# A change to a kernel

A Trainium2 kernel in raw Bass. Each change is traced through the code before it is run; then its result is given, and at the end why.

## The inputs

The reference program's inputs, by name, type and shape:

~~~text
L0_attn_hidden_states: float32 [4, 256, 512]
L0_attn_Wqkv: float32 [512, 544]
L0_attn_Wo: float32 [512, 512]
L0_ffn_qweight_gu: uint32 [64, 2752]
L0_ffn_qzeros_gu: uint32 [4, 344]
L0_ffn_scales_gu: float32 [4, 2752]
L0_ffn_g_idx_gu: int32 [512]
L0_ffn_qweight_down: uint32 [172, 512]
L0_ffn_qzeros_down: uint32 [10, 64]
L0_ffn_scales_down: float32 [10, 512]
L0_ffn_g_idx_down: int32 [1376]
~~~

## The kernel

This version passes the check below. Parts that the changes do not touch are left out, as marked.

~~~python
from contextlib import ExitStack
import numpy as np
import concourse.bass as bass
from concourse import mybir
F32 = mybir.dt.float32
F32R = mybir.dt.float32r
I32 = mybir.dt.int32
U8 = mybir.dt.uint8
BF16 = mybir.dt.bfloat16
ALU = mybir.AluOpType
ACT = mybir.ActivationFunctionType
AX_X = mybir.AxisListType.X
P = 128
EPS = 1e-5
STEP = 32
def alibi_slopes(n):
    cp2 = 2 ** int(np.floor(np.log2(n)))
    base = 2.0 ** (-2.0 ** (-(np.log2(cp2) - 3)))
    return [float(np.float32(v)) for v in base ** np.arange(1, n + 1, dtype=np.float64)]
class Steps:
    def __init__(self, eng, sem, base=0):
        self.eng, self.sem, self.base, self.n = eng, sem, base, 0
    def did(self, ins):
        ins.then_inc(self.sem, 1)
        self.n += 1
    def wait(self):
        self.eng.wait_ge(self.sem, self.base + self.n)
def macaron_block(nc, x_in, w_qkv, w_o, qw_gu, qz_gu, sc_gu, gi_gu, qw_d, qz_d, sc_d, gi_d, out):
    B, S, D = x_in.shape
    T = B * S
    HD = (w_qkv.shape[1] - D) // 2
    NH = D // HD
    F = qw_d.shape[0] * 8
    G_GU, G_D = sc_gu.shape[0], sc_d.shape[0]
    TT = T // P
    KT = D // P
    NJ = (F + P - 1) // P
    HALF = 4 * P
    NHALF = T // HALF
    SEC = (0, 3, 7, NJ)
    SECW = (SEC[1] * P, (SEC[2] - SEC[1]) * P, F - SEC[2] * P)
# ... lines 42 to 47 stand in the diff
    assert (D, HD, S, TT % 4, NHALF) == (512, 16, 2 * P, 0, 2)
    def jw(j):
        return min(P, F - j * P)
    x_tiles = x_in.rearrange("b (t p) d -> (b t) p d", p=P)
# ... lines 52 to 57 stand in the diff
              for n, w in enumerate(SECW)]
    q_rows = nc.dram_tensor("q_rows", (B, 2, P, KT * S), F32, kind="Internal").ap()
    slope_rows = nc.dram_tensor("slope_rows", (2, HD, NS * S), F32, kind="Internal").ap()
    d_rows = nc.dram_tensor("down_rows", (G_D, D + D // 4), F32, kind="Internal").ap()
    at = [(nc.sbuf_base + 255) // 256 * 256]
    def place(name, shape, dt, size):
        t = nc.alloc_sbuf_tensor_at(name, shape, dt, offset=at[0])
        n = int(np.prod(shape[1:])) * size
        at[0] += (n + 63) // 64 * 64
# ... lines 67 to 72 stand in the diff
    xn = place("xn", [P, 2, D], F32, 4)
    ident = place("ident", [P, P], F32, 4)
    above = place("above", [P, P], F32, 4)
    ident_b = place("ident_b", [P, P], BF16, 2)
    causal = place("causal", [P, P], BF16, 2)
    pid = place("pid", [P, 4], I32, 4)
    pmask = place("pmask", [P, 8], F32, 4)
    kmask = place("kmask", [P, 2], F32, 4)
    slope = place("slope", [P, 2, NS], F32, 4)
    slope_in = place("slope_in", [P, NS], F32, 4)
# ... lines 83 to 92 left out
    dq_at = at[0]
    raw = place("raw", [P, 3, 2 * P], I32, 4)
    raw_d = place("raw_d", [P, 2, D], I32, 4)
    wf = place("wf", [P, 2, D], F32, 4)
    zs = [place(f"zs{n}", [P, KT, 2, w], U8, 1) for n, w in enumerate(SECW)]
    at[0] = max(at[0], dq_at + 4 * (KT * (D + 9 * HD) + KT * D + KT * S))
    ff_at = at[0] = (at[0] + 255) // 256 * 256
# ... lines 100 to 102 left out
    tail_at = at[0]
# ... lines 104 to 106 left out
    top = at[0]
    at[0] = ff_at
    zw = place("zw", [64, WPR], I32, 4)
    zi = place("zi", [64, F], I32, 4)
    z8 = place("z8", [64, F], U8, 1)
    assert at[0] <= tail_at
    at[0] = dq_at
    wqkv = place("wqkv", [P, KT, D + 9 * HD], F32, 4)
    wo = place("wo", [P, KT, D], F32, 4)
    xa = place("xa", [P, KT, S], F32, 4)
    assert at[0] <= ff_at
    at[0] = ff_at
    pt_b = place("pt_b", [P, 4, 2, S], F32, 4)
    at_t = place("at_t", [P, 2, KT, S], F32, 4)
# ... lines 121 to 127 stand in the diff
    two = place("two", [P, 2, S], F32R, 4)
    far_at = tail_at + 2 * KT * 2 * SECW[1] * 4
    assert at[0] <= far_at
    at[0] = far_at
    qp_b = place("qp_b", [P, NS, S], F32R, 4)
    pt_a = place("pt_a", [P, 4, 2, S], F32, 4)
    pt_far = place("pt_far", [P, 4, 2, P], F32, 4)
# ... lines 135 to 140 stand in the diff
    pt = (pt_a, pt_b)
    assert top <= nc.sbuf_usable_end, (top, nc.sbuf_usable_end)
    ctx = ExitStack()
    with ctx:
        bank = [ctx.enter_context(nc.psum_tensor(f"bank{n}", [P, 512], F32)) for n in range(6)]
        wide = ctx.enter_context(nc.psum_tensor("bank6_7", [P, 1024], F32))
        bank += [wide[:, 0:512], wide[:, 512:1024]]
        acc = bank[0:4]
        gate_ps, up_ps = bank[4], bank[5]
        def sem(name):
            return ctx.enter_context(nc.semaphore(name))
# ... lines 152 to 166 left out
        s_ok = [sem(f"scale_rows_in_dram{n}") for n in range(3)]
        z_ok = [sem(f"zero_rows_in_dram{n}") for n in range(3)]
        d_rows_ok = sem("down_rows_in_dram")
        gathered = [sem(f"rows_gathered{n}") for n in range(3)]
        d_gathered = [sem(f"down_rows_gathered{j}") for j in range(NJ)]
        low4_ok = sem("nibble_mask_ready")
        gu_w = sem("gate_up_weight")
        gu_hi = sem("gate_up_hi_ready")
        gu_lo = sem("gate_up_lo_ready")
        d_w = sem("down_weight")
# ... lines 177 to 182 stand in the diff
        xt_hi = sem("xt_hi_ready")
        xt_lo = sem("xt_lo_ready")
        gate_ok = sem("gate_done")
        up_ok = sem("up_done")
        sil_ok = sem("silu_done")
        h_ok = sem("h_done")
        h_hi = sem("h_hi_ready")
        h_lo = sem("h_lo_ready")
        down_ok = sem("down_done")
        sum_ok = sem("token_tile_summed")
# ... lines 193 to 204 left out
        w_zeros = sem("k_weight_gaps_zeroed")
# ... lines 206 to 208 left out
        a_kp = sem("k_rows_ready")
# ... lines 210 to 212 left out
        a_qlo = sem("q_lo_ready")
        q_out = [sem(f"q_rows_in_dram{b}") for b in range(B)]
        q_in = [sem(f"q_rows_placed{b}") for b in range(B)]
        a_s = sem("scores_done")
        a_max = sem("max_ready")
# ... lines 218 to 220 left out
        m_in = [sem(f"max_rows_placed{b}") for b in range(B)]
        a_st = sem("shifted_scores_t_done")
        a_exp = sem("exp_done")
# ... lines 224 to 233 left out
        def tile_no(kind, s, t):
            return {"ffn": 4 * s + t + (8 if s >= 2 else 0), "attn": 8 + 2 * s + t}[kind]
        def jt(s, p):
            return ROWS1[p] if s == 1 else p
        def score_units(b, n):
            first = 2 + n if b == 1 else 4 * n // 3
            count = 1 + (n == 8) if b == 1 else 1 + (n % 3 == 2)
            return [] if b >= B or n > 8 else range(first, first + count)
        def ln_bank(b, t):
            return bank[6 + t] if b == 0 else (bank[7 - t] if b == 1 else bank[t])
        def kv_bank(b):
            return bank[6 + b] if b < 2 else bank[0]
        def q_bank(b, h):
            return bank[6 + h] if b == 0 else (bank[7 - h] if b == 1 else bank[1 - h])
        def out_bank(b, t):
            return bank[6 + t] if b == B - 1 else (bank[1 - t] if b == 0 else bank[t])
        def sums_bank(g):
            return bank[2 + g % 2]
        def normed(b):
            return xa if b == B - 1 else at_t[:, b % 2, :, :]
        def section(j):
            n = 0 if j < SEC[1] else (1 if j < SEC[2] else 2)
            return n, slice((j - SEC[n]) * P, (j - SEC[n]) * P + jw(j))
# ... lines 257 to 264 left out
        def d_weights(part, j):
            return w_d[0:jw(j), j, part, :]
        def tr_bank(s, t):
            return bank[t] if s == 0 else bank[6 + t % 2]
        @block.sync
        def _(sp):
            def load_raw(j):
                if j >= 3:
                    sp.wait_ge(gu_w, j - 2)
                for e in range(2):
                    src = bass.AP(qw_gu.tensor, j * P, [[2 * F, D // 8], [F, 2], [1, jw(j)]])
                    dst = raw[64 * e:64 * e + 64, j % 3, 0:2 * jw(j)].rearrange("p (g n) -> p g n", g=2)
                    sp.dma_start(dst, src).then_inc(raw_in[j % 3], 16)
            def load_raw_d(j):
                if j >= 2:
                    sp.wait_ge(d_w, j - 1)
                src = bass.AP(qw_d.tensor, j * (P // 8) * D, [[D, jw(j) // 8], [0, 8], [1, D]])
# ... lines 282 to 292 left out
            for n in (1, 2):
                cols = z8[0:2 * G_GU, SEC[n] * P:SEC[n] * P + SECW[n]].bitcast(F32)
                sp.dma_start(z_rows[n].rearrange("r (g n) -> (r g) n", g=2), cols).then_inc(z_ok[n], 16)
            sp.wait_ge(z_bytes[2], 1)
            sp.dma_start(d_rows[:, D:D + D // 4], z8[32:32 + G_D, 0:D].bitcast(F32)).then_inc(d_rows_ok, 16)
# ... lines 298 to 307 left out
            qkv_rows = w_qkv.rearrange("(k p) n -> p k n", p=P)
            sp.dma_start(wqkv[:, :, 0:D], qkv_rows[:, :, 0:D]).then_inc(aw_in, 16)
            sp.dma_start(wqkv[:, :, D + 8 * HD:D + 9 * HD], qkv_rows[:, :, D + HD:D + 2 * HD])\
                .then_inc(aw_in, 16)
            for c in (0, 2, 3, 4, 6, 7):
                cols = slice(D + c * HD, D + (c + 1) * HD)
                sp.dma_start(wqkv[:, :, cols], qkv_rows[:, :, D:D + HD]).then_inc(aw_in, 16)
            wo_rows = w_o.rearrange("(m o r) n -> m r o n", m=4, o=NO)
            for m in range(4):
                sp.dma_start(wo[32 * m:32 * m + 32, :, :], wo_rows[m]).then_inc(aw_in, 16)
# ... lines 318 to 323 stand in the diff
            for s in range(2):
                for r, part, rows in ((0, 64 * s, 1), (1, 64 * s + 32, 1), (2, 1, 2), (12, 12, 4)):
# ... lines 326 to 332 stand in the diff
                dst = qp[b][:, :, :].bitcast(F32).rearrange("p h q -> p (h q)")
                for s in range(2):
                    sp.dma_start(dst[64 * s + 16:64 * s + 32, :], slope_rows[s]).then_inc(q_in[b], 16)
            def q_to_dram(b, h):
                sp.wait_ge(a_qhi, 2 * b + h + 1)
                sp.wait_ge(a_qlo, 2 * b + h + 1)
                for part in range(2):
                    sp.dma_start(q_rows[b, part, :, 2 * h * S:2 * (h + 1) * S],
                                 qst[:, part, 2 * h:2 * h + 2, :].bitcast(F32).rearrange("p m q -> p (m q)"))\
                        .then_inc(q_out[b], 16)
            def q_to_rows(b, h):
                sp.wait_ge(q_out[b], 64 if b == 1 else 32 * (h + 1))
                dst = qp[b][:, :, :].bitcast(F32).rearrange("p (o m) q -> p o (m q)", o=NO)
                for s in range(2):
                    for row0, part in ((0, 0), (32, 1), (48, 0)):
                        src = bass.AP(q_rows.tensor, ((2 * b + part) * P + HD * s) * KT * S + 2 * h * S,
                                      [[KT * S, HD], [2 * HD * KT * S, NO], [1, 2 * S]])
                        rows = dst[64 * s + row0:64 * s + row0 + HD, :, 2 * h * S:2 * (h + 1) * S]
                        sp.dma_start(rows, src).then_inc(q_in[b], 16)
# ... lines 352 to 359 left out
            q_to_rows(1, 0)
            q_to_rows(1, 1)
            sp.wait_ge(up_ok, 2 * NJ)
            constant_rows(2)
            for h in range(2):
                q_to_dram(2, h)
                q_to_rows(2, h)
            sp.wait_ge(a_st, 2 * NU)
            constant_rows(3)
            for h in range(2):
# ... lines 370 to 375 stand in the diff
                n, cols = section(j)
# ... lines 377 to 382 stand in the diff
                sp.wait_ge(x_upd, TT + t + 1)
                sp.dma_start(out_tiles[t], x[:, t, :]).then_inc(stored, 16)
            sp.wait_ge(stored, 16 * TT)
        @block.gpsimd
        def _(pool):
            st = Steps(pool, pool_step)
            st.did(nc.gpsimd.iota(pid[:, 0:1], [[0, 1]], base=0, channel_multiplier=1))
            nc.gpsimd.memset(gidx[:, KT + NJ - 1:KT + NJ], 0).then_inc(gi_zeroed, 1)
            nc.gpsimd.memset(low4[:, :], 15).then_inc(low4_ok, 1)
# ... lines 392 to 396 left out
            nc.gpsimd.affine_select(out=ident[:, :], in_=ident[:, :], compare_op=ALU.not_equal, fill=1.0,
                                    base=0, pattern=[[-1, P]], channel_multiplier=1).then_inc(consts, 1)
            nc.gpsimd.affine_select(out=above[:, :], in_=above[:, :], compare_op=ALU.is_ge, fill=-1e30,
                                    base=0, pattern=[[-1, P]], channel_multiplier=1).then_inc(causal_f, 1)
            def groups(cols, count):
                g, neg = gidx[:, cols], gneg[:, cols]
                st.did(nc.gpsimd.tensor_scalar(neg, g, 0.0, float(count), ALU.is_lt, ALU.mult))
                st.wait()
                st.did(nc.gpsimd.tensor_tensor(g, neg, g, ALU.add))
# ... lines 406 to 415 left out
            def gather_down(j):
                row = bass.IndirectOffsetOnAxis(ap=gidx[0:jw(j), KT + j:KT + j + 1], axis=0)
                dst = w_d[0:jw(j), j, :, :].rearrange("p a n -> p (a n)")[:, 0:D + D // 4].bitcast(F32)
                nc.gpsimd.indirect_dma_start(dst, None, d_rows, row).then_inc(d_gathered[j], 16)
            pool.wait_ge(gi_sel, 2)
            groups(slice(0, KT), G_GU)
# ... lines 422 to 429 left out
            groups(slice(KT, KT + NJ), G_D)
# ... lines 431 to 443 left out
            pool.wait_ge(z_ok[2], 16)
            for kt in range(KT):
                gather_scales(2, kt)
                gather_zeros(2, kt)
            gather_down(3)
            for j in range(4, NJ):
                gather_down(j)
            pool.wait_ge(d_lo, NJ)
            pool.wait_ge(gu_lo, NJ)
# ... lines 453 to 469 stand in the diff
                                  allow_small_or_imprecise_dtypes=True))
            pool.wait_ge(masks_ok, 3)
            st.wait()
            far = vp[:, :, :, :, :].rearrange("p b t u d -> p (b t u d)")[:, 0:S]
            st.did(nc.gpsimd.tensor_scalar(far, kconst[:, :], kmask[:, 0:1], kmask[:, 1:2], ALU.is_ge, ALU.mult))
            st.did(nc.gpsimd.tensor_scalar(kconst[:, :], kconst[:, :], pmask[:, 2:3], pmask[:, 3:4], ALU.mult,
                                           ALU.add))
            st.wait()
            nc.gpsimd.tensor_tensor(kconst[:, :], kconst[:, :], far, ALU.add).then_inc(k_base, 1)
            pool.wait_ge(k_base, 1)
            nc.gpsimd.memset(vp[:, :, :, :, :], 1.0).then_inc(v_ones, 1)
            for b in range(B):
                for n in range(NU):
                    o, u = divmod(n, 3)
                    pool.wait_ge(a_exp, 2 * (NU * b + n) + 2)
# ... lines 485 to 488 left out
                    nc.gpsimd.affine_select(out=p, in_=p, compare_op=ALU.is_ge, fill=0.0, base=0,
# ... lines 490 to 492 left out
        def _(act):
# ... lines 494 to 501 left out
            scale_rows(0, slice(0, SECW[0]), slice(0, SECW[0]))
            act.dma_start(zw[32:32 + G_D, 0:D // 8], qz_d).then_inc(zd_in, 16)
# ... lines 504 to 511 left out
            scale_rows(1, slice(0, SECW[1]), slice(SEC[1] * P, SEC[2] * P))
            scale_rows(2, slice(0, SECW[2]), slice(SEC[2] * P, F))
            act.dma_start(d_rows[:, 0:D], sc_d).then_inc(d_rows_ok, 16)
# ... lines 515 to 535 left out
            def h_high(s, p):
                n = NJ * s + p
                act.wait_ge(h_ok, n + 1)
                if n >= 2:
                    act.wait_ge(down_ok, n - 1)
                nc.scalar.copy(hs[0:jw(jt(s, p)), n % 2, 0, :], hf[0:jw(jt(s, p)), n % 2, :]).then_inc(h_hi, 1)
            def x_copy(b, t):
                act.wait_ge(tr_ok, tile_no("attn", b, t) + 1)
                nc.scalar.copy(xa[:, :, t * P:(t + 1) * P],
                               ln_bank(b, t)[:, :].rearrange("p (k n) -> p k n", k=KT)).then_inc(a_xt, 1)
            def k_high(b):
                act.wait_ge(a_kv, b + 1)
# ... lines 548 to 554 stand in the diff
                if b >= 1 and h == 0:
                    act.wait_ge(q_out[b - 1], 64)
                src = q_bank(b, h)[:, :].rearrange("p (m q) -> p m q", m=2)
                nc.scalar.activation(qst[:, 0, 2 * h:2 * h + 2, :], src, ACT.Copy, scale=HD ** -0.5)\
# ... lines 559 to 565 stand in the diff
                act.wait_ge(a_mlo, b + 1)
                act.wait_ge(q_in[b], 16 * 14)
                for s in range(2):
                    for r in range(2):
                        act.dma_start(qp[b][64 * s + 18 + r:64 * s + 19 + r, :, :].bitcast(F32),
                                      two[s:NH:2, r, :].bitcast(F32)).then_inc(m_in[b], 16)
            def exps(b, n):
                o, u = divmod(n, 3)
                g, e = NO * b + o, NU * b + n
                if u < 2 and g >= 2:
# ... lines 576 to 578 left out
                for s in range(2):
                    act.wait_ge(a_st, 2 * e + s + 1)
                    dst = pt[o % 2][:, 2 * u:2 * u + 2, s, :] if u < 2 else pt_far[:, :, s, :]
                    src = bank[4 + s][:, :].rearrange("p (h q) -> p h q", h=2 if u < 2 else 4)
                    nc.scalar.activation(dst, src, ACT.Exp).then_inc(a_exp, 1)
            def even_heads(g):
# ... lines 585 to 587 left out
                for dst, m in ((num, 4), (den, 5)):
                    nc.scalar.activation(dst[:, :], sums_bank(g)[:, 0:S], ACT.Copy, scale=pmask[:, m:m + 1])\
# ... lines 590 to 595 left out
            nc.scalar.copy(z8[32:32 + G_D, 0:D], zi[32:32 + G_D, 0:D]).then_inc(z_bytes[2], 1)
# ... lines 597 to 636 left out
            def between(b, n):
# ... lines 638 to 646 left out
                if n == 9 and b + 1 < B:
                    max_high(b + 1)
                if n == 10 and b + 1 < B:
                    max_to_rows(b + 1)
                if b == B - 1 and n in (8, 10):
                    act.wait_ge(a_st, 2 * NU * (B - 1))
# ... lines 653 to 655 left out
            for b in range(B):
                for n in range(NU):
# ... lines 658 to 664 left out
            even_heads(NO * B - 1)
# ... lines 666 to 675 left out
        def _(dve):
# ... lines 677 to 683 left out
            def rstd_seed(half):
                a, u, y = nwt[:, 0, :], nwt[:, 1, :], rstd[:, 4 * half:4 * half + 4]
                st.wait()
                st.did(nc.vector.tensor_scalar(a, mv[:, 4 * half:4 * half + 4, 1], EPS, None, ALU.add))
# ... lines 688 to 691 left out
                st.did(nc.vector.tensor_scalar(y.bitcast(I32), u.bitcast(I32), -1.0, float(0x5f3759df),
                                               ALU.mult, ALU.add))
                st.did(nc.vector.tensor_scalar(a, a, -0.5, None, ALU.mult))
            def rstd_step(half):
                a, u, y = nwt[:, 0, :], nwt[:, 1, :], rstd[:, 4 * half:4 * half + 4]
                st.wait()
                st.did(nc.vector.tensor_tensor(u, y, y, ALU.mult))
                st.wait()
                st.did(nc.vector.tensor_tensor(u, u, a, ALU.mult))
                st.wait()
                st.did(nc.vector.scalar_tensor_tensor(out=y, in0=u, scalar=1.5, in1=y, op0=ALU.add,
                                                      op1=ALU.mult))
# ... lines 704 to 708 left out
            def xn_tile(n, tile, spread=False):
# ... lines 710 to 715 left out
                nc.vector.tensor_scalar(dst, src, mv[:, tile, 0:1],
                                        rstd[:, tile:tile + 1], ALU.subtract, ALU.mult).then_inc(xn_ok, 1)
# ... lines 718 to 725 left out
            def gu_weight(j):
# ... lines 727 to 740 left out
                nc.vector.tensor_tensor(w, w, gu_weights(0, j).bitcast(F32), ALU.mult).then_inc(gu_w, 1)
# ... lines 742 to 745 left out
            def d_weight(j):
# ... lines 747 to 754 left out
                st.did(nc.vector.scalar_tensor_tensor(out=w, in0=words, scalar=1.0,
                                                      in1=d_weights(1, j).bitcast(U8)[:, 0:D],
                                                      op0=ALU.subtract, op1=ALU.subtract))
                st.wait()
                nc.vector.tensor_tensor(w, w, d_weights(0, j).bitcast(F32), ALU.mult).then_inc(d_w, 1)
# ... lines 760 to 763 left out
            def h_mul(s, p):
# ... lines 765 to 769 left out
                nc.vector.tensor_tensor(hf[0:jw(jt(s, p)), n % 2, :], sil[0:jw(jt(s, p)), n % 2, :],
                                        up_ps[0:jw(jt(s, p)), :], ALU.mult).then_inc(h_ok, 1)
# ... lines 772 to 777 left out
            def ffn_out(s, tiles=range(4)):
                for t in tiles:
                    dve.wait_ge(*((sum_ok, 3 * s + t + 1) if t < 3 else (down_ok, NJ * (s + 1))))
                    r = x[:, 4 * (s % 2) + t, :]
                    nc.vector.scalar_tensor_tensor(out=r, in0=acc[t][:, :], scalar=0.5, in1=r,
                                                   op0=ALU.mult, op1=ALU.add).then_inc(x_upd, 1)
# ... lines 784 to 789 left out
            def unpack(n, rows, lo, hi):
                z = zi[rows, 8 * lo:8 * hi].rearrange("p (w e) -> p w e", e=8)
                for e in range(8):
                    nc.vector.tensor_scalar(z[:, :, e], zw[rows, lo:hi], 4 * e, 15,
# ... lines 794 to 796 left out
            unpack(0, slice(0, 2 * G_GU), 0, SECW[0] // 8)
# ... lines 798 to 800 left out
            for e in range(2):
                rows = slice(64 * e, 64 * e + 64)
                nc.vector.tensor_copy(gidx[rows, 0:KT], graw[rows, e:2 * KT:2]).then_inc(gi_sel, 1)
# ... lines 804 to 816 left out
            unpack(1, slice(0, 2 * G_GU), SECW[0] // 8, F // 8)
            dve.wait_ge(zd_in, 16)
            unpack(2, slice(32, 32 + G_D), 0, D // 8)
# ... lines 820 to 856 left out
            def partition_masks():
# ... lines 858 to 865 left out
                st.did(nc.vector.tensor_copy(pmask[:, 6:7], block))
                st.did(nc.vector.tensor_copy(pmask[:, 7:8], pair))
                st.did(nc.vector.tensor_copy(pmask[:, 5:6], pid[:, 3:4]))
                st.wait()
                for col, src, value in ((0, 6, 0.0), (1, 6, 3.0), (2, 7, 8.0), (3, 7, 9.0), (4, 5, 0.0)):
                    st.did(nc.vector.tensor_scalar(pmask[:, col:col + 1], pmask[:, src:src + 1], value, None,
                                                   ALU.is_equal))
                st.did(nc.vector.tensor_scalar(pmask[:, 6:7], pmask[:, 6:7], 2.0, None, ALU.is_equal))
                st.wait()
                st.did(nc.vector.tensor_tensor(pmask[:, 0:1], pmask[:, 0:1], pmask[:, 6:7], ALU.add))
                st.wait()
                nc.vector.tensor_tensor(pmask[:, 0:1], pmask[:, 0:1], pmask[:, 1:2], ALU.subtract)\
                    .then_inc(masks_ok, 1)
            def key_steps():
# ... lines 880 to 884 left out
                st.did(nc.vector.tensor_scalar(far, thr, 20.0, -1e30, ALU.is_ge, ALU.mult))
                st.did(nc.vector.tensor_scalar(pmask[:, 7:8], thr, 28.0, None, ALU.is_lt))
                st.wait()
                nc.vector.tensor_tensor(far, far, pmask[:, 7:8], ALU.mult).then_inc(masks_ok, 1)
                nc.vector.tensor_scalar(thr, thr, -19.0 - P / STEP, float(STEP), ALU.add, ALU.mult)\
                    .then_inc(masks_ok, 1)
            def slope_table():
                for s in range(2):
                    for h in range(NS):
                        a, m = divmod(h, 4)
                        ins = nc.vector.memset(slope[64 * s:64 * s + 64, 0, h:h + 1], SLOPES[8 * m + 2 * a + s])
                        ins.then_inc(slopes_set, 1)
# ... lines 897 to 906 left out
                    nc.vector.tensor_copy(slope_in[row0:row0 + 1, :], slope[row0:row0 + 1, 1, :])\
                        .then_inc(slopes_ok, 1)
            def tables():
                dve.wait_ge(consts, 1)
                dve.wait_ge(causal_f, 1)
                nc.vector.tensor_copy(ident_b[:, :], ident[:, :]).then_inc(tables_ok, 1)
                nc.vector.tensor_copy(causal[:, :], above[:, :]).then_inc(tables_ok, 1)
            def maxima(b, k):
                o, u = divmod(k, 3)
# ... lines 916 to 926 stand in the diff
                nc.vector.tensor_tensor(two[0:NH, 1, :], bank[6][0:NH, 0:S], two[0:NH, 0, :].bitcast(F32),
                                        ALU.subtract).then_inc(a_mlo, 1)
            def q_low(b, h):
                dve.wait_ge(a_qhi, 2 * b + h + 1)
                src = q_bank(b, h)[:, :].rearrange("p (m q) -> p m q", m=2)
                nc.vector.scalar_tensor_tensor(out=qst[:, 1, 2 * h:2 * h + 2, :], in0=src, scalar=HD ** -0.5,
                                               in1=qst[:, 0, 2 * h:2 * h + 2, :].bitcast(F32),
# ... lines 934 to 939 stand in the diff
                    dve.wait_ge(a_st, 2 * NU)
                    dve.wait_ge(a_pv, NO)
                if b == 2:
                    dve.wait_ge(slopes_out, 16 * 10)
                dve.wait_ge(a_khi, b + 1)
                rest = two[:, 1, :].bitcast(F32)
                src = kv_bank(b)
                st.did(nc.vector.scalar_tensor_tensor(out=rest, in0=src[:, 0:S], scalar=pmask[:, 1:2],
                                                      in1=kconst[:, :], op0=ALU.mult, op1=ALU.add))
                for u in range(2):
                    nc.vector.tensor_copy(vp[:, b % 3, :, u, u * HD:(u + 1) * HD],
# ... lines 951 to 959 stand in the diff
                    nc.vector.scalar_tensor_tensor(out=dst[:, :], in0=sums_bank(g)[:, S:2 * S],
                                                   scalar=pmask[:, m:m + 1], in1=dst[:, :],
                                                   op0=ALU.mult, op1=ALU.add).then_inc(a_odd, 1)
            def normalise(g):
                b, o = divmod(g, NO)
                dve.wait_ge(a_odd, 2 * g + 2)
                st.did(nc.vector.stream_shuffle(den[:, :], den[:, :], [(r + HD) % (2 * HD) for r in range(2 * HD)]))
                st.wait()
                st.did(nc.vector.reciprocal(den[:, :], den[:, :]))
# ... lines 969 to 971 left out
                nc.vector.tensor_tensor(normed(b)[:, o, :], num[:, :], den[:, :], ALU.mult).then_inc(a_norm, 1)
            def attn_out(b, t):
                dve.wait_ge(a_y, 2 * b + t + 1)
                r = x[:, 2 * b + t, :]
                nc.vector.tensor_tensor(r, r, out_bank(b, t)[:, :], ALU.add).then_inc(a_x, 1)
            for j in range(NJ):
                def units(slot):
                    k = 3 * (j - 6) + slot - 2
                    if 0 <= k < NU:
# ... lines 981 to 1015 left out
            def between(b, n):
# ... lines 1017 to 1039 left out
                if b >= 1 and n in ((6, 8) if b == B - 1 else (9, 11)):
                    attn_out(b - 1, int(n > 6 if b == B - 1 else n > 9))
                if b == B - 1:
# ... lines 1043 to 1059 left out
                if n == 9 and b + 1 < B:
                    max_low(b + 1)
            for b in range(B):
                for n in range(NU):
# ... lines 1064 to 1074 left out
            normalise(NO * B - 2)
            odd_heads(NO * B - 1)
            h_mul(2, 0)
            h_low(2, 0)
            normalise(NO * B - 1)
            h_mul(2, 1)
            h_low(2, 1)
            attn_out(B - 1, 0)
            attn_out(B - 1, 1)
# ... lines 1084 to 1103 left out
        def _(pe):
            def transposes(n, ps):
                pe.wait_ge(xn_ok, n + 1)
                for k in range(KT):
                    ins = nc.tensor.transpose(ps[:, k * P:(k + 1) * P], xn[:, n % 2, k * P:(k + 1) * P],
                                              ident[:, :])
                ins.then_inc(tr_ok, 1)
# ... lines 1111 to 1117 left out
            def gate_up(s, p, gu):
# ... lines 1119 to 1122 left out
                if s == 2 and j >= SEC[1] and gu == 0:
                    pe.wait_ge(refilled[j - SEC[1]], 16)
                if s == 2 and p == 0 and gu == 0:
                    pe.wait_ge(a_exp, 2 * NU * B)
                if n >= 1:
                    pe.wait_ge(*((sil_ok, n) if gu == 0 else (h_ok, n)))
                ps = (gate_ps, up_ps)[gu]
                for k in range(KT):
                    if s == 0 and gu == 0 and k == 0:
                        pe.wait_ge(gu_hi, j + 1)
                        pe.wait_ge(gu_lo, j + 1)
                    for q, (a, b) in enumerate(PARTS):
                        ins = nc.tensor.matmul(ps[0:jw(j), :], w_gu(a, k, gu, j), xt[:, b, k, :],
                                               start=(k == 0 and q == 0), stop=(k == KT - 1 and q == 2))
                ins.then_inc((gate_ok, up_ok)[gu], 1)
            def down(s, p):
# ... lines 1139 to 1144 stand in the diff
                if s in (1, 3) and p == 0:
                    pe.wait_ge(x_upd, 4 * s)
                if s == 2 and p == 0:
                    pe.wait_ge(a_norm, NO * B)
                    pe.wait_ge(xt_lo, 12)
                for t in range(4):
                    for q, (a, b) in enumerate(PARTS):
                        ins = nc.tensor.matmul(acc[t][:, :], hs[0:jw(j), n % 2, a, t * P:(t + 1) * P],
                                               w_d[0:jw(j), j, b, :],
                                               start=(p == 0 and q == 0), stop=(p == NJ - 1 and q == 2))
                    if p == NJ - 1 and t < 3:
                        ins.then_inc(sum_ok, 1)
                ins.then_inc(down_ok, 1)
            def project_kv(b):
                pe.wait_ge(a_xt, 2 * b + 2)
                pe.wait_ge(a_qlo, (1, 3, 6, 8)[b])
                ps = kv_bank(b)
                for k in range(KT):
                    nc.tensor.matmul(ps[:, 0:S], wqkv[:, k, D:D + 8 * HD], xa[:, k, :], start=(k == 0),
                                     stop=(k == KT - 1))
                for kt in range(2):
                    for k in range(KT):
                        ins = nc.tensor.matmul(ps[:, S + kt * HD:S + (kt + 1) * HD],
                                               xa[:, k, kt * P:(kt + 1) * P],
                                               wqkv[:, k, D + 8 * HD:D + 9 * HD],
                                               start=(k == 0), stop=(k == KT - 1))
                ins.then_inc(a_kv, 1)
            def project_q(b, h, steps=range(8)):
# ... lines 1173 to 1179 stand in the diff
                    ins = nc.tensor.matmul(q_bank(b, h)[:, m * S:(m + 1) * S],
                                           wqkv[:, k, (2 * h + m) * P:(2 * h + m + 1) * P], xa[:, k, :],
                                           start=(k == 0), stop=(k == KT - 1))
                if steps[-1] == 7:
                    ins.then_inc(a_q, 1)
            def scores(b, k):
# ... lines 1186 to 1218 stand in the diff
                    ins = nc.tensor.transpose(bank[6][0:NH, t * P:(t + 1) * P], nm[:, t, :], ident[:, :])
                ins.then_inc(a_mt, 1)
            def shifted_scores(b, n):
                o, u = divmod(n, 3)
# ... lines 1223 to 1239 stand in the diff
                b, o = divmod(g, NO)
                pe.wait_ge(a_sel, 3 * g + 2)
                if g == 0:
                    pe.wait_ge(x_upd, 8)
                if g >= 2:
                    pe.wait_ge(a_odd, 2 * g - 2)
                for u in range(2):
                    for i in range(4):
                        ins = nc.tensor.matmul(sums_bank(g)[32 * i:32 * i + 32, u * S:(u + 1) * S],
                                               vp[:, b % 3, 0, u, :], pt[o % 2][:, i, u, :],
                                               start=(u == 0), stop=False, skip_group_check=True)
                ins.then_inc(a_near, 1)
            def far_values(g):
                b, o = divmod(g, NO)
                pe.wait_ge(a_sel, 3 * g + 3)
                for u in range(2):
                    for i in range(4):
                        ins = nc.tensor.matmul(sums_bank(g)[32 * i:32 * i + 32, u * S + P:(u + 1) * S],
                                               vp[:, b % 3, 1, u, :], pt_far[:, i, u, :],
                                               start=False, stop=True, skip_group_check=True)
                ins.then_inc(a_pv, 1)
            def project_out(b, t, steps):
                pe.wait_ge(a_norm, NO * b + steps[-1] + 1)
                for k in steps:
                    ins = nc.tensor.matmul(out_bank(b, t)[:, :], normed(b)[:, k, t * P:(t + 1) * P],
                                           wo[:, k, :], start=(k == 0), stop=(k == KT - 1))
                if steps[-1] == KT - 1:
                    ins.then_inc(a_y, 1)
            def between(b, n):
                if (b, n) in ((0, 3), (0, 9)):
                    if n == 3:
# ... lines 1271 to 1277 stand in the diff
                if b == 0 and n in (4, 5, 6, 7):
                    h, half = divmod(n - 4, 2)
                    project_q(2, h, range(4 * half, 4 * half + 4))
                if (b, n) in ((0, 10), (0, 11), (1, 0), (1, 1)):
                    h, half = b, n % 2
                    project_q(3, h, range(4 * half, 4 * half + 4))
                if (b, n) in ((0, 8), (1, 2)):
                    project_kv(b + 2)
                if b >= 1:
                    quarters = (4, 4, 5, 5, 6, 6, 8, 8) if b == B - 1 else (5, 8, 9, 9, 10, 10, 11, 11)
                    for q, step in enumerate(quarters):
# ... lines 1289 to 1295 stand in the diff
                            project_out(b - 1, t, range(k, k + 1))
                if b == B - 1 and n in (7, 9):
                    for t in range(n - 7, n - 5):
                        ffn_transposes(2, t)
                if n == 9 and b + 1 < B:
                    max_transposes(b + 1)
            pe.wait_ge(consts, 1)
            for t in range(2):
                ffn_transposes(0, t)
            for t in range(2, 4):
# ... lines 1306 to 1317 left out
            for j in range(NJ):
                def unit(slot):
                    k = 3 * (j - 6) + slot - 2
                    if 0 <= k < NU:
# ... lines 1322 to 1327 left out
                if j == 3:
                    pe.wait_ge(aw_in, 16 * 12)
                    pe.wait_ge(w_zeros, 2)
                    project_q(0, 0)
                    project_q(0, 1)
                if j == 4:
                    project_kv(0)
                    pe.wait_ge(a_qlo, 2)
                    transposes(tile_no("attn", 1, 0), ln_bank(1, 0))
                if j == 5:
                    project_q(1, 0)
                if j == 6:
                    project_kv(1)
                unit(0)
                gate_up(1, j, 1)
                unit(1)
# ... lines 1344 to 1350 stand in the diff
                    project_q(1, 1)
                unit(2)
                if j == NJ - 1:
                    max_transposes(0)
            scores(1, 0)
            down(1, NJ - 1)
            scores(1, 1)
            for b in range(B):
                for n in range(NU):
                    shifted_scores(b, n)
# ... lines 1361 to 1370 left out
            near_values(NO * B - 1)
            gate_up(2, 0, 0)
            far_values(NO * B - 1)
# ... lines 1374 to 1377 left out
            project_out(B - 1, 0, range(KT))
            project_out(B - 1, 1, range(KT))
# ... lines 1380 to 1400 left out
def kernel(**inputs):
# ... lines 1402 to 1405 left out
    for name in _INS:
# ... lines 1407 to 1410 left out
        args.append(nc.dram_tensor(f"in_{name}", a.shape, mybir.dt.from_np(a.dtype), kind="ExternalInput").ap())
    shape = inputs["L0_attn_hidden_states"].shape
    out = nc.dram_tensor("out", shape, F32, kind="ExternalOutput").ap()
# ... lines 1414 to 1416 left out
~~~

## The check

Each version is built for the chip and then run in the instruction-level simulator with its race detector on. The run must end, and the outputs must be finite and agree with the reference within bounds. A version can fail by a data race, a semaphore race, a deadlock, NaN or inf, wrong values, a read of memory that it has not written, or a refusal by the build. The simulator fills memory that was never written with NaN and refuses most reads of bytes that still belong to an earlier tile.

## Change 1, to the kernel above

~~~diff
--- before.py
+++ after.py
@@ -42,6 +42,7 @@
     NO = NH // 8
     NU = 3 * NO
     NS = NH // 2
+    KP_J = SEC[1]
     ROWS1 = list(range(SEC[1], NJ)) + list(range(SEC[1]))
     SLOPES = alibi_slopes(NH)
     WPR = F // 8
@@ -52,6 +53,7 @@
     out_tiles = out.rearrange("b (t p) d -> (b t) p d", p=P)
     spill = [None] + [nc.dram_tensor(f"gate_up_part{n}", (P, 2 * KT * 2 * SECW[n]), F32, kind="Internal").ap()
                       for n in (1, 2)]
+    spill_d = nc.dram_tensor("down_part", (P, 2 * 2 * D), F32, kind="Internal").ap()
     s_rows = [nc.dram_tensor(f"scale_rows{n}", (G_GU, 2 * w), F32, kind="Internal").ap()
               for n, w in enumerate(SECW)]
     z_rows = [nc.dram_tensor(f"zero_rows{n}", (G_GU, 2 * w // 4), F32, kind="Internal").ap()
@@ -67,6 +69,7 @@
         return t
     x = place("x", [P, TT, D], F32, 4)
     w_near = place("w_near", [P, 2, KT, 2, SECW[0]], F32R, 4)
+    wd_at = at[0]
     w_d = place("w_d", [P, NJ, 2, D], F32R, 4)
     xt_at = at[0]
     xt = place("xt", [P, 2, KT, HALF], F32R, 4)
@@ -121,7 +124,7 @@
     assert at[0] <= tail_at
     qp_a = place("qp_a", [P, NS, S], F32R, 4)
     qst = place("qst", [P, 2, KT, S], F32R, 4)
-    kp = place("kp", [P, 3, S], F32R, 4)
+    steps = place("steps", [P, S], F32R, 4)
     kconst = place("kconst", [P, S], F32, 4)
     vp = place("vp", [P, 3, 2, 2, 2 * HD], F32, 4)
     nm = place("nm", [P, 2, NH], F32, 4)
@@ -135,6 +138,9 @@
     num = place("num", [P, S], F32, 4)
     den = place("den", [P, S], F32, 4)
     assert at[0] <= top, (at[0], top)
+    at[0] = wd_at + KP_J * 2 * D * 4
+    kp = place("kp", [P, 3, 2, S], F32R, 4)
+    assert at[0] <= wd_at + (KP_J + 2) * 2 * D * 4
     at[0] = xt_at
     qp_c = place("qp_c", [P, NS, S], F32R, 4)
     qp = (qp_a, qp_b, qp_c, qp_a)
@@ -177,6 +183,9 @@
         d_hi = sem("down_hi_ready")
         d_lo = sem("down_lo_ready")
         spilled = sem("tail_spilled")
+        d_spilled = sem("down_tiles_spilled")
+        d_refilled = sem("down_tiles_refilled")
+        k_gaps = sem("k_blocks_zeroed")
         refilled = [sem(f"tile{j}_refilled") for j in range(SEC[1], NJ)]
         xn_ok = sem("xn_ready")
         tr_ok = sem("xn_transposed")
@@ -318,6 +327,8 @@
             for n in (1, 2):
                 part = w_sec[n][:, :, :, :, :].bitcast(F32).rearrange("p a k g n -> p (a k g n)")
                 sp.dma_start(spill[n], part).then_inc(spilled, 16)
+            d_part = w_d[:, KP_J:KP_J + 2, :, :].bitcast(F32).rearrange("p j a n -> p (j a n)")
+            sp.dma_start(spill_d, d_part).then_inc(d_spilled, 16)
             sp.wait_ge(spilled, 32)
             sp.wait_ge(slopes_wide, 1)
             sp.wait_ge(steps_ok, 1)
@@ -326,7 +337,7 @@
                     sp.dma_start(slope_rows[s, r:r + rows], qp_a[part:part + rows, :, :].bitcast(F32)
                                  .rearrange("o h q -> o (h q)")).then_inc(slopes_out, 16)
                 sp.dma_start(slope_rows[s, 4:12].rearrange("r (h q) -> r h q", h=NS),
-                             kp[3:11, 2, :].bitcast(F32).unsqueeze(1).to_broadcast([8, NS, S]))\
+                             steps[3:11, :].bitcast(F32).unsqueeze(1).to_broadcast([8, NS, S]))\
                     .then_inc(slopes_out, 16)
             sp.wait_ge(slopes_out, 16 * 10)
             def constant_rows(b):
@@ -370,6 +381,7 @@
                 q_to_dram(3, h)
                 q_to_rows(3, h)
             sp.wait_ge(a_st, 2 * NU * B)
+            sp.dma_start(d_part, spill_d).then_inc(d_refilled, 16)
             sp.wait_ge(a_pv, NO * B)
             sp.wait_ge(a_norm, NO * B)
             for j in range(SEC[1], NJ):
@@ -377,6 +389,7 @@
                 whole = w_sec[n][:, :, :, :, :].bitcast(F32).rearrange("p a k g n -> p (a k g n)")
                 split = [v.rearrange("p (n c) -> p n c", c=SECW[n])[:, :, cols] for v in (whole, spill[n])]
                 sp.dma_start(*split).then_inc(refilled[j - SEC[1]], 16)
+            sp.wait_ge(d_refilled, 16)
             for done in refilled:
                 sp.wait_ge(done, 16)
             for t in range(TT):
@@ -453,17 +466,22 @@
             for c in (1, 5):
                 nc.gpsimd.memset(wqkv[:, :, D + c * HD:D + (c + 1) * HD], 0.0).then_inc(w_zeros, 1)
             pool.wait_ge(spilled, 32)
+            pool.wait_ge(d_spilled, 16)
+            pool.wait_ge(down_ok, NJ + 2)
+            for u in range(2):
+                gap = kp[64 - 64 * u:128 - 64 * u, :, u, :]
+                nc.gpsimd.memset(gap.bitcast(F32), 0.0).then_inc(k_gaps, 1)
             pool.wait_ge(up_ok, NJ + 4)
+            pool.wait_ge(k_gaps, 2)
             pool.wait_ge(slopes_ok, 4)
             nc.gpsimd.tensor_copy(qp_a[:, :, :],
                                   slope_in[:, :].unsqueeze(2).to_broadcast([P, NS, S])).then_inc(slopes_wide, 1)
-            steps = kp[:, 2, :]
             st.did(nc.gpsimd.memset(kconst[:, :], 1.0))
             st.wait()
             st.did(nc.gpsimd.affine_select(out=kconst[:, :], in_=kconst[:, :], compare_op=ALU.is_ge, fill=0.0,
                                            base=3 * STEP, pattern=[[1, S]], channel_multiplier=-STEP))
             st.wait()
-            nc.gpsimd.affine_select(out=steps, in_=kconst[:, :], compare_op=ALU.is_ge, fill=0.0, base=-2 * STEP - 1,
+            nc.gpsimd.affine_select(out=steps[:, :], in_=kconst[:, :], compare_op=ALU.is_ge, fill=0.0, base=-2 * STEP - 1,
                                     pattern=[[-1, S]], channel_multiplier=STEP).then_inc(steps_ok, 1)
             pool.wait_ge(steps_ok, 1)
             st.did(nc.gpsimd.iota(kconst[:, :], [[1, S]], base=-P, channel_multiplier=0,
@@ -548,7 +566,7 @@
                 if b >= 2:
                     act.wait_ge(m_in[b - 2], 64)
                 else:
-                    act.wait_ge(a_kp, b)
+                    act.wait_ge(a_kp, 2 * b)
                 nc.scalar.copy(two[:, 0, :], kv_bank(b)[:, 0:S]).then_inc(a_khi, 1)
             def q_high(b, h):
                 act.wait_ge(a_q, 2 * b + h + 1)
@@ -559,7 +577,7 @@
                     .then_inc(a_qhi, 1)
             def max_high(b):
                 act.wait_ge(a_mt, b + 1)
-                act.wait_ge(a_kp, min(b + 2, B))
+                act.wait_ge(a_kp, 2 * min(b + 2, B))
                 nc.scalar.copy(two[0:NH, 0, :], bank[6][0:NH, 0:S]).then_inc(a_mhi, 1)
             def max_to_rows(b):
                 act.wait_ge(a_mhi, b + 1)
@@ -916,11 +934,11 @@
                 e = NU * b + k
                 if k == 0 and b >= 1:
                     dve.wait_ge(a_mt, b)
-                h0, heads = (4 * o, 4) if u == 0 else (4 * o + 2 * u - 2, 2)
-                for s in range(2):
-                    dve.wait_ge(a_s, 2 * e + s + 1)
-                    nc.vector.tensor_reduce(nm[:, min(u, 1), 2 * h0 + s:2 * (h0 + heads) + s - 1:2],
-                                            bank[6 + s][:, :].rearrange("p (h n) -> p h n", h=heads),
+                for i in range(2):
+                    h0, rows = (4 * o + 2 * i, 4) if u == 0 else (4 * o + 2 * u - 2 + i, 2)
+                    dve.wait_ge(a_s, 2 * e + i + 1)
+                    nc.vector.tensor_reduce(nm[:, min(u, 1), 2 * h0:2 * h0 + rows],
+                                            bank[6 + i][:, :].rearrange("p (h n) -> p h n", h=rows),
                                             AX_X, ALU.max, negate=True).then_inc(a_max, 1)
             def max_low(b):
                 dve.wait_ge(a_mhi, b + 1)
@@ -934,6 +952,7 @@
                                                op0=ALU.mult, op1=ALU.subtract).then_inc(a_qlo, 1)
             def k_low(b):
                 if b == 0:
+                    dve.wait_ge(k_gaps, 2)
                     dve.wait_ge(k_base, 1)
                     dve.wait_ge(v_ones, 1)
                 if b == 3:
@@ -951,9 +970,11 @@
                                           src[:, S:S + 2 * HD].rearrange("p (t d) -> p t d", t=2))\
                         .then_inc(a_vp, 1)
                 st.wait()
-                nc.vector.scalar_tensor_tensor(out=kp[:, b % 3, :], in0=two[:, 0, :].bitcast(F32),
-                                               scalar=pmask[:, 0:1], in1=rest, op0=ALU.mult, op1=ALU.add)\
-                    .then_inc(a_kp, 1)
+                for u in range(2):
+                    rows = slice(64 * u, 64 * u + 64)
+                    nc.vector.scalar_tensor_tensor(out=kp[rows, b % 3, u, :], in0=two[rows, 0, :].bitcast(F32),
+                                                   scalar=pmask[rows, 0:1], in1=rest[rows, :],
+                                                   op0=ALU.mult, op1=ALU.add).then_inc(a_kp, 1)
             def odd_heads(g):
                 dve.wait_ge(a_even, 2 * g + 2)
                 for dst, m in ((num, 5), (den, 4)):
@@ -1139,6 +1160,8 @@
                 n, j = NJ * s + p, jt(s, p)
                 pe.wait_ge(h_hi, n + 1)
                 pe.wait_ge(h_lo, n + 1)
+                if s == 2 and j == KP_J:
+                    pe.wait_ge(d_refilled, 16)
                 if s == 0:
                     pe.wait_ge(d_hi, j + 1)
                     pe.wait_ge(d_lo, j + 1)
@@ -1173,7 +1196,7 @@
                 if steps[0] == 0:
                     pe.wait_ge(a_xt, 2 * b + 2)
                     if h == 1 and b == 1:
-                        pe.wait_ge(a_kp, b)
+                        pe.wait_ge(a_kp, 2 * b)
                         pe.wait_ge(a_vp, 2 * b)
                 for n in steps:
                     m, k = divmod(n, KT)
@@ -1186,33 +1209,28 @@
                 o, u = divmod(k, 3)
                 if k == 0:
                     pe.wait_ge(q_in[b], 16 * 14)
-                    pe.wait_ge(a_kp, b + 1)
+                    pe.wait_ge(a_kp, 2 * b + 2)
                     if b == 0:
                         pe.wait_ge(tables_ok, 2)
                         pe.wait_ge(a_qlo, 4)
-                        pe.wait_ge(a_kp, 2)
+                        pe.wait_ge(a_kp, 4)
                         pe.wait_ge(a_vp, 4)
                     else:
                         pe.wait_ge(a_mlo, b)
-                else:
-                    pe.wait_ge(a_max, 2 * (NU * b + k))
-                heads = 4 if u == 0 else 2
-                for s in range(2):
-                    ps = bank[6 + s][:, :].rearrange("p (h n) -> p h n", h=heads)
-                    nc.tensor.matmul(ps[:, :, 4 * P // heads - P:], ident_b[:, :],
-                                     causal[:, :].unsqueeze(1).to_broadcast([P, heads, P]),
+                rows, keys, tile = (4, P, 0) if u == 0 else (2, S, 1)
+                for i in range(2):
+                    if k >= 1:
+                        pe.wait_ge(a_max, 2 * (NU * b + k - 1) + i + 1)
+                    ps = bank[6 + i][:, :].rearrange("p (r n) -> p r n", r=rows)
+                    nc.tensor.matmul(ps[:, :, keys - P:], ident_b[:, :],
+                                     causal[:, :].unsqueeze(1).to_broadcast([P, rows, P]),
                                      start=True, stop=False, skip_group_check=True)
-                for i in range(heads):
-                    for s in range(2):
-                        rows = slice(64 * s, 64 * s + 64)
-                        w = 4 * P // heads
-                        h = 4 * o + i if u == 0 else 4 * o + 2 * u - 2 + i
-                        ins = nc.tensor.matmul(bank[6 + s][:, i * w:(i + 1) * w],
-                                               qp[b][rows, h, min(u, 1) * P:(min(u, 1) + 1) * P],
-                                               kp[rows, b % 3, 0:w], start=False, stop=(i == heads - 1),
+                    for r in range(0, rows, 2):
+                        h = 4 * o + 2 * i + r // 2 if u == 0 else 4 * o + 2 * u - 2 + i
+                        ins = nc.tensor.matmul(ps[:, r:r + 2, :], qp[b][:, h, tile * P:(tile + 1) * P],
+                                               kp[:, b % 3, :, 0:keys], start=False, stop=(r == rows - 2),
                                                skip_group_check=True)
-                        if i == heads - 1:
-                            ins.then_inc(a_s, 1)
+                    ins.then_inc(a_s, 1)
             def max_transposes(b):
                 pe.wait_ge(a_max, 2 * NU * (b + 1))
                 for t in range(2):
@@ -1223,17 +1241,16 @@
                 e = NU * b + n
                 if n == 0:
                     pe.wait_ge(m_in[b], 64)
-                if e >= 1:
-                    pe.wait_ge(a_exp, 2 * e)
-                else:
+                if e == 0:
                     pe.wait_ge(h_ok, 2 * NJ)
                 heads = 2 if u < 2 else 4
                 for s in range(2):
-                    rows = slice(64 * s, 64 * s + 64)
+                    if e >= 1:
+                        pe.wait_ge(a_exp, 2 * e - 1 + s)
                     if u < 2:
-                        w, q = kp[rows, b % 3, 0:P], qp[b][rows, 4 * o + 2 * u:4 * o + 2 * u + 2, :]
+                        w, q = kp[:, b % 3, s, 0:P], qp[b][:, 4 * o + 2 * u:4 * o + 2 * u + 2, :]
                     else:
-                        w, q = kp[rows, b % 3, P:S], qp[b][rows, 4 * o:4 * o + 4, P:S]
+                        w, q = kp[:, b % 3, s, P:S], qp[b][:, 4 * o:4 * o + 4, P:S]
                     nc.tensor.matmul(bank[4 + s][:, :].rearrange("p (h q) -> p h q", h=heads), w, q, start=True, stop=True)\
                         .then_inc(a_st, 1)
             def near_values(g):
@@ -1271,7 +1288,7 @@
                         pe.wait_ge(x_upd, 8)
                     else:
                         pe.wait_ge(a_qlo, 6)
-                        pe.wait_ge(a_kp, 3)
+                        pe.wait_ge(a_kp, 6)
                         pe.wait_ge(a_vp, 6)
                     for t in range(2):
                         transposes(tile_no("attn", 2 + (n == 9), t), ln_bank(2, t))
@@ -1289,7 +1306,7 @@
                         if step == n:
                             t, k = divmod(q, 4)
                             if k == 0 and b == 1:
-                                pe.wait_ge(*((a_kp, 4) if t else (a_qlo, 7)))
+                                pe.wait_ge(*((a_kp, 8) if t else (a_qlo, 7)))
                                 pe.wait_ge(a_vp, 8 * t)
                             if k == 0 and b >= 2:
                                 pe.wait_ge(a_x, 2 * b - 2)
@@ -1344,7 +1361,7 @@
                 if j >= 1:
                     down(1, j - 1)
                 if j == 4:
-                    pe.wait_ge(a_kp, 1)
+                    pe.wait_ge(a_kp, 2)
                     pe.wait_ge(a_vp, 2)
                     transposes(tile_no("attn", 1, 1), ln_bank(1, 1))
                 if j == 5:
~~~

### Trace

1. Hunks in order.
- `KP_J = SEC[1]` = 3; new DRAM `spill_d` of (128, 2048) fp32.
- `wd_at` records the start of `w_d`.
- The old `kp` slot becomes `steps` [P, S]; `kp` becomes [P, 3, 2, S], laid over `w_d` tiles 3 and 4.
- New semaphores `d_spilled`, `d_refilled`, `k_gaps`.
- SP: spill of `d_part`, `steps` as DMA source, refill after `a_st`, final wait on `d_refilled`.
- Pool: waits on `d_spilled` and `down_ok`, two memsets of `kp` gaps, wait on `k_gaps`, `steps[:, :]` as output.
- ACT: `a_kp` counts doubled.
- DVE: `maxima` indexes banks 6, 7 by `i`; `k_low` waits on `k_gaps` and writes `kp` in two halves.
- PE: `down` waits on `d_refilled`; `a_kp` doubled; `scores` and `shifted_scores` contract over 128 rows with per-bank waits on `a_max` and `a_exp`.

2. Constants. D = 512, HD = 16, so NH = 32, NO = 4, NU = 12, NS = 16, B = 4. `k = 3*(j-6)+slot-2` reaches 11 at j = 10, slot 1, consistent with NJ = 11. ROWS1 = [3, ..., 10, 0, 1, 2].

3. Space. `kp` is 3·2·256·4 = 6144 bytes; two `w_d` tiles are 2·2·512·4 = 8192 bytes, so the assert holds. `steps` takes 1024 bytes where `kp` took 3072. The layout shrinks.

4. Do the memsets overwrite `w_d` tiles 3, 4 while a matmul still reads them? Pass s = 0 gives `down_ok` 1..11. Pass s = 1 runs `down(1, 0)` on tile 3 (12) and `down(1, 1)` on tile 4 (13). `pool.wait_ge(down_ok, NJ + 2)` is 13, and the Trainium skill, "TensorE: Matmul & The Clock Gate", has matmuls ending in program order. `pool.wait_ge(d_spilled, 16)` orders the spill's read before the memsets. DVE writes follow through `dve.wait_ge(k_gaps, 2)`.

5. Is the spill issued after tiles 3, 4 are complete? It stands right after the `w_sec` spills; the waits before it lie in lines 298 to 307, which are left out. The printed `load_raw_d(j)` waits on `d_w >= j - 1`, which for j = 10 means nine weights begun, with `d_hi`/`d_lo` not named. The order cannot be established from printed lines; it remains a risk.

6. Does the new Pool wait deadlock? In the PE loop `down(1, j - 1)` for j = 2 makes `down_ok` 13. The first PE wait that leans on Pool's later work is `a_kp >= 2` at j = 4. Pool's next wait, `up_ok >= NJ + 4` = 15, comes from `gate_up(1, 3, 1)`, later than j = 2. `w_zeros` is incremented before the new waits. `d_spilled` depends only on SP reaching that line, before `sp.wait_ge(spilled, 32)`. No cycle appears.

7. Who writes every byte of `kp` that is read? Gap u = 0 is rows 64:128 of block 0, gap u = 1 is rows 0:64 of block 1, for all three slots. `k_low` writes rows 0:64 of block 0 and rows 64:128 of block 1 in slot `b % 3`. Together they cover the slot read as `kp[:, b % 3, ...]`. The DVE operands `two[rows, 0]`, `rest[rows]`, `pmask[rows]` all start at partition 64·u, the same quadrant. The two memsets touch disjoint partitions. They write an F32R tile through an F32 view that a float32r matmul then reads; the Trainium skill does not say whether the build accepts that, so this is a second open risk.

8. The zero rows now multiply `qp[b]` rows of the other half, so those must be finite. Per half s: `q_to_rows` fills rows 0:16, 32:48, 48:64 and `constant_rows` rows 16:32. Count: 2 + 2·6 = 14 DMAs, matching `q_in >= 16 * 14` at k = 0. All 128 rows are written before the first read, and `m_in[b] >= 64` covers both halves' rows 18, 19.

9. `a_kp`. Each `k_low` adds 2, in DVE order, so 2(b+1) means `k_low(b)` done. Old 1, 2, 3, 4, b, b+1, min(b+2, B) become 2, 4, 6, 8, 2b, 2b+2, 2·min(b+2, B). `k_high` for b = 1 waits for 2 before overwriting `two[:, 0]`, which both halves of `k_low(0)` read. Every printed wait is doubled; one in left-out lines cannot be checked. Slot 0 reuse at b = 3 is under `dve.wait_ge(a_st, 2 * NU)`.

10. `scores` indices. u = 0: ps is [P, 4, 128]; the causal matmul with `start=True` writes all columns (`keys - P` = 0). For i = 1, r = 2: h = 4o + 3, output rows 2:4, moving `kp[:, slot, :, 0:128]` of 256 columns. Row r = 2·(h − h0) + s. `maxima` writes `nm` columns 2·h0 to 2·h0 + 4 with h0 = 4o + 2i, so column 2h + s, the old layout (`2*h0 + s` step 2). u = 1: ps is [P, 2, 256]; causal lands on columns 128:256 of each row; one matmul of 512 columns adds there and overwrites columns 0:128, whose bits the `start=True` cleared, by the Trainium skill, "PSUM — Partial Sum Buffer". h = 4o + i, `nm` columns 2h, 2h + 1; u = 2 gives h = 4o + 2 + i. All 32 columns of both tiles are covered over o = 0..3.

11. `a_s` and `a_max`. Both count bank 6 then bank 7 per unit: e gives 2e + 1, 2e + 2. For k = 1, b = 0, i = 0 the wait is `a_max >= 1`, the reduce of bank 6 of unit 0; i = 1 waits for 2. For b = 3, k = 11: e = 47, waits 93, 94, the reduces of unit 46. DVE reads bank 7 while PE writes bank 6, separate banks though one tensor `wide`. Do later PE users lose an order? Each `scores` call still ends having waited for 2e, the old value, and `max_transposes` waits `2 * NU * (b + 1)`.

12. `shifted_scores`. `exps(e)` increments `a_exp` to 2e + 1 (bank 4) and 2e + 2 (bank 5). At e, s waits 2e − 1 + s = 2(e − 1) + 1 + s, the read of bank 4 + s in unit e − 1. For e = 47: 93, 94. Stationary `kp[:, slot, s, 0:P]` is zero outside half s, so the product equals the old 64-row one.

13. Refill. `sp.wait_ge(a_st, 2 * NU * B)` = 96 is the last `shifted_scores` matmul, the last `kp` reader; `scores(3, ·)` precede it in PE order, and `k_low(3)` precedes those through `a_kp >= 8`. `down(2, p)` has j = p; tile 3 waits `d_refilled >= 16`, tile 4 and pass 3 follow on PE. One DMA owns that semaphore.

14. `steps`. The `affine_select` writes all of it; SP reads rows 3:11 after `steps_ok >= 1`. Its bytes are the first third of the old `kp` slot; `kconst`, `vp`, `nm`, `two` shift down 2048 bytes within the tail region freed by `spilled >= 32` and `up_ok`, which Pool waits for first.

15. Weighing. No printed line shows a fault. The riskiest new access is the Pool memset over `w_d` tiles 3 and 4, closed by `pool.wait_ge(d_spilled, 16)` and `pool.wait_ge(down_ok, NJ + 2)`. Open points are the spill's order after the weight writes, a left-out `a_kp` wait, and the F32 memset feeding a float32r matmul. The forecast is a pass.

Verdict before the run: it passes the check (chance of passing: 66 in 100).

### Result

The version failed with a data race.

~~~text
RaceCondition: Serialization hazard (Pool instruction with Q7 core 4 writing SBUF partitions 64-79 then Pool instruction with Q7 core 0 writing SBUF partitions 64-79): the earlier instruction is Pool instruction #57 and engine Pool is only synchronized with Pool instructions through #28 when the current instruction issues; two Q7 cores both reading, or both writing, the same 16 SBUF partitions at the same time can corrupt data and hang the Pool engine (seen on trn2 hardware). Make the Pool engine wait for the earlier instruction's completion before it issues the current one.
Earlier instruction:
I-487 :  PL Memset out=[dt.float32@wqkv_87_set+592:[[2624, 128], [656, 4], [1, 16]]] mode=Const constant=0  update:S[k_weight_gaps_zeroed]++1
Current instruction:
I-491 :  PL Memset wait:S[down_done]>=13 out=[dt.float32@kp_104_set+98304:[[1536, 64], [512, 3], [1, 256]]] mode=Const constant=0  update:S[k_blocks_zeroed]++1
~~~

## Trying a fix

The message pairs two Pool memsets. The earlier, #57, writes wqkv at offset 592 = D + 5·HD on 128 partitions, so core 4 has partitions 64-79. The current one is the added `gap` memset for u = 0: it starts at partition 64, and cores are counted from the operand's start, so core 0 has 64-79. Pool waits for `spilled`, `d_spilled` and `down_ok` in between, but for none of its own work past #28; `w_zeros` is awaited by PE only. The line `gap = kp[64 - 64 * u:128 - 64 * u, :, u, :]` sets this off. The repair must make Pool wait for both wqkv memsets before the first gap memset. The u = 1 memset gives cores 0-3 partitions 0-63, disjoint from the first, and `k_gaps` already guards the following copy.

~~~diff
--- before.py
+++ after.py
@@ -469,4 +469,5 @@
             pool.wait_ge(d_spilled, 16)
             pool.wait_ge(down_ok, NJ + 2)
+            pool.wait_ge(w_zeros, 2)
             for u in range(2):
                 gap = kp[64 - 64 * u:128 - 64 * u, :, u, :]
~~~

`w_zeros` receives one increment from each of the two wqkv memsets, so a count of 2 proves that #57 has ended before a core starts on the shifted partitions. Both increments precede the wait in Pool's own stream, so no deadlock arises, and no space changes. What remains is a second fault hidden behind this one: a left-out `a_kp` count, the zeroed blocks as float32r operands, or the refill. The printed orders for these hold, which favours a pass. Chance of passing: 82 in 100.

The patched version passed the check.

The run confirms that `pool.wait_ge(w_zeros, 2)` orders the first gap memset behind both `wqkv` memsets; the patched version was not run on a chip. It cures the fault and keeps the whole change. The run asked for no wait between the two gap memsets. "`w_zeros` is awaited by PE only" holds for the printed lines; left-out lines could hold another wait. "The printed orders for these hold" reaches too far: a left-out `a_kp` count has no printed order, and whether the zeroed blocks may feed a float32r matmul is not a question of order. The printed code shows no other place to mend.

## Why change 1 failed

The rule that decides the case comes from the message: where two different Q7 cores both write, or both read, the same 16 SBUF partitions in two Pool instructions, even in different tensors, the later instruction needs a wait for the earlier one's completion. The Trainium skill, "GPSIMD Engine Reference", says consecutive Pool instructions are no barrier between cores.

Before the change, the next Pool instruction, the `qp_a` copy, covered all 128 partitions from partition 0, so each core kept the partitions it had in the `wqkv` memsets. It also stood behind `up_ok >= NJ + 4`, which PE raises after its own `pe.wait_ge(w_zeros, 2)`. The new wait on `down_ok` is met one trip earlier, at j = 2.

The trace in hindsight. Step 7 closed the memsets with "The two memsets touch disjoint partitions", comparing them only with each other. No step compared the first one with its Pool neighbour, `nc.gpsimd.memset(wqkv[:, :, D + c * HD:D + (c + 1) * HD], 0.0)`, printed in the same hunk. Step 6 touched the place with "`w_zeros` is incremented before the new waits", used only against deadlock, where issue order is enough; the increment comes at completion, which issue order does not give.

Step 15 picked the right instruction but called it closed by `d_spilled` and `down_ok`, which order the spill and the matmuls, and not the earlier Pool memsets. Its "No printed line shows a fault" is false: the missing Pool wait on `w_zeros` is in the printed hunk.

The counts in steps 3, 4 and 8 to 13 recount correctly. The open points (spill position, unseen `a_kp` waits, F32 view of `kp`) are untouched by the patch, and the patched version passed with them: none of them brought a failure in the check.

To carry over. When a change adds or moves a Pool instruction, or drops a wait before one, and an operand of it starts at another partition than those of earlier Pool instructions, list those that write the partitions it writes, or read the partitions it reads, in any tensor, and check that Pool waits for their completion, directly or through another engine's count raised after such a wait.
